# End-of-kernel drain: last softmax blocks transposed through DVE and DMA, job pacing over the last four blocks, and a new final collection and store for the last batch

A Trainium2 kernel in Tile, reviewed for correctness before it was run.

## The reference

~~~python
import numpy as np
import jax
import jax.numpy as jnp
def _softmax(x, axis=-1):
    return jax.nn.softmax(x, axis=axis)
def _gelu(x):
    return jax.nn.gelu(x, approximate=True)
def _silu(x):
    return jax.nn.silu(x)
def _sigmoid(x):
    return jax.nn.sigmoid(x)
def _layernorm(x, axis=-1, eps=1e-05):
    m = jnp.mean(x, axis=axis, keepdims=True)
    v = jnp.var(x, axis=axis, keepdims=True)
    return (x - m) / jnp.sqrt(v + eps)
def _scatter_add(tgt, idx, src, axis=0):
    return tgt.at[idx].add(src)
def _segment_sum(src, seg, n):
    return jax.ops.segment_sum(src, seg, n)
kernel_name = 'mk_prb_d1_jaxref_r8_0d6f52'
def setup_inputs(seed: int=0):
    np.random.seed(seed)
    _w = jnp.asarray
    def _L0_attn_setup():
        import jax, jax.numpy as jnp
        import numpy as np
        DIM_IN, DIM_K, DIM_V, N_QUERY = (128, 128, 128, 8)
        def _kaiming_uniform(key, shape):
            fan_in = shape[-2] if len(shape) > 1 else shape[-1]
            gain = 1.0 / np.sqrt(3.0)
            bound = gain * np.sqrt(3.0 / fan_in)
            return jax.random.uniform(key, shape, jnp.float32, -bound, bound)
        key = jax.random.key(seed)
        kx, kq, kk, kv, ko = jax.random.split(key, 5)
        x = jax.random.normal(kx, (4, 256, DIM_IN), dtype=jnp.float32)
        proj_q = _kaiming_uniform(kq, (N_QUERY, DIM_IN, DIM_K))
        proj_k = _kaiming_uniform(kk, (DIM_IN, DIM_K))
        proj_v = _kaiming_uniform(kv, (DIM_IN, DIM_V))
        proj_o = _kaiming_uniform(ko, (N_QUERY, DIM_IN, DIM_V))
        return {'x': x, 'proj_q': proj_q, 'proj_k': proj_k, 'proj_v': proj_v, 'proj_o': proj_o}
    _L0_attn_in = _L0_attn_setup()
    def _L0_ffn_setup():
        import jax, jax.numpy as jnp
        import numpy as np
        A, M, H = (4, 128, 128)
        E, N = (8, 512)
        key = jax.random.key(seed)
        kx, k1, k2 = jax.random.split(key, 3)
        x = jax.random.normal(kx, (A, M, H), dtype=jnp.float32)
        w1 = jax.random.normal(k1, (E, H, N), dtype=jnp.float32) * 0.02
        w2 = jax.random.normal(k2, (E, N, H), dtype=jnp.float32) * 0.02
        return {'x': x, 'w1': w1, 'w2': w2}
    _L0_ffn_in = _L0_ffn_setup()
    _d = {'L0_attn_x': _L0_attn_in['x'], 'L0_attn_proj_q': _L0_attn_in['proj_q'], 'L0_attn_proj_k': _L0_attn_in['proj_k'], 'L0_attn_proj_v': _L0_attn_in['proj_v'], 'L0_attn_proj_o': _L0_attn_in['proj_o'], 'L0_ffn_w1': _L0_ffn_in['w1'], 'L0_ffn_w2': _L0_ffn_in['w2']}
    _x0 = _d['L0_attn_x']
    _d['L0_attn_x'] = jax.random.normal(jax.random.fold_in(jax.random.key(seed), 1), (8, 1024, 128), dtype=_x0.dtype)
    del _x0
    return _d
def reference(L0_attn_x, L0_attn_proj_q, L0_attn_proj_k, L0_attn_proj_v, L0_attn_proj_o, L0_ffn_w1, L0_ffn_w2):
    def _L0_attn_ref(x, proj_q, proj_k, proj_v, proj_o):
        import jax, jax.numpy as jnp
        import numpy as np
        DIM_IN, DIM_K, DIM_V, N_QUERY = (128, 128, 128, 8)
        def _kaiming_uniform(key, shape):
            fan_in = shape[-2] if len(shape) > 1 else shape[-1]
            gain = 1.0 / np.sqrt(3.0)
            bound = gain * np.sqrt(3.0 / fan_in)
            return jax.random.uniform(key, shape, jnp.float32, -bound, bound)
        Q = jnp.einsum('bnd,hdk->bhnk', x, proj_q)
        K = jnp.einsum('bmd,dk->bmk', x, proj_k)
        V = jnp.einsum('bmd,dv->bmv', x, proj_v)
        logits = jnp.einsum('bhnk,bmk->bhnm', Q, K)
        weights = jax.nn.softmax(logits, axis=-1)
        O = jnp.einsum('bhnm,bmv->bhnv', weights, V)
        Y = jnp.einsum('bhnv,hdv->bnd', O, proj_o)
        return Y
    def _L0_ffn_ref(x, w1, w2):
        import jax, jax.numpy as jnp
        import numpy as np
        A, M, H = (4, 128, 128)
        E, N = (8, 512)
        mid = jnp.einsum('amh,ehn->aemn', x, w1)
        out = jnp.einsum('aemn,enh->amh', mid, w2)
        return out
    x = L0_attn_x
    xn = _layernorm(x, axis=-1)
    x = x + _L0_attn_ref(xn, L0_attn_proj_q, L0_attn_proj_k, L0_attn_proj_v, L0_attn_proj_o) + _L0_ffn_ref(xn, L0_ffn_w1, L0_ffn_w2)
    return x
_drawn_inputs = setup_inputs
def setup_inputs(seed=0):
    import zlib
    import numpy as np
    out = dict(_drawn_inputs(seed))
    spreads = {}
    factors = {}
    for name, (base, spread) in spreads.items():
        noise = np.random.default_rng([zlib.crc32(name.encode()), seed]).standard_normal(out[name].shape)
        drawn = base * np.exp(spread * noise) if base else spread * noise
        out[name] = jnp.asarray(drawn.astype(out[name].dtype))
    for name, factor in factors.items():
        out[name] = (out[name] * factor).astype(out[name].dtype)
    return out
~~~

## The kernel before

This version passed the check below.

~~~python
from contextlib import ExitStack
import concourse.bass as bass
import concourse.tile as tile
from concourse import act_sets, mybir
from concourse.bass import ts
from concourse.masks import make_identity
from concourse._compat import with_exitstack
F32 = mybir.dt.float32
AF = mybir.ActivationFunctionType
ALU = mybir.AluOpType
AX = mybir.AxisListType
PSUM = bass.MemoryType.PSUM
@with_exitstack
def kernel_body(
    ctx: ExitStack,
    tc: tile.TileContext,
    x: bass.AP,
    proj_q: bass.AP,
    proj_k: bass.AP,
    proj_v: bass.AP,
    proj_o: bass.AP,
    w1: bass.AP,
    w2: bass.AP,
    out: bass.AP,
):
    nc = tc.nc
    ctx.enter_context(tc.manual_schedule())
    P = 128
    HP = P // 2
    EPS = 1e-5
    EXP_AND_LN = [s.name for s in act_sets.SETS].index("natural_log_exp_and_others")
    B, S, D = x.shape
    H = proj_q.shape[0]
    NE, _, NF = w1.shape
    NB = S // P
    GN = 4
    GS = GN * P
    NFC = NF // P
    Q = 32
    NQ = P // Q
    HC = NB // 2
    assert D == P and S == 2 * GS and NB == 2 * GN and NF == GS and H == 2 * GN
    assert NE * NFC == 32 and 2 <= B <= 8
    NS = B * H * NB
    LAG = 12
    const = ctx.enter_context(tc.tile_pool(name="const", bufs=1))
    batch = ctx.enter_context(tc.tile_pool(name="batch", bufs=2))
    late = ctx.enter_context(tc.tile_pool(name="late", bufs=1))
    rows = ctx.enter_context(tc.tile_pool(name="rows", bufs=3))
    work = ctx.enter_context(tc.tile_pool(name="work", bufs=2))
    small = ctx.enter_context(tc.tile_pool(name="small", bufs=4))
    ps_sc = ctx.enter_context(tc.tile_pool(name="ps_sc", bufs=2, space=PSUM))
    ps_acc = ctx.enter_context(tc.tile_pool(name="ps_acc", bufs=1, space=PSUM))
    def blocks(t):
        return t.rearrange("p (c d) -> p c d", d=P)
    def slot(name):
        return ps_sc.tile([P, S], F32, tag="sc", name=name)
    banks, pwf = [0], []
    def bank(name):
        banks[0] = (banks[0] + 1) % (3 if pwf else 4)
        return ps_acc.tile([P, GS], F32, tag=f"acc{banks[0]}", name=name)
    xs, xns, xnTs, qTs, vfs = {}, {}, {}, {}, {}
    def chunked(t):
        return t.rearrange("(c p) d -> p c d", p=P)
    def rows_tile(name):
        return rows.tile([P, NB, D], F32, tag="rows", name=name)
    def load_rows(b):
        xns[b] = rows_tile(f"xn_{b}")
        nc.sync.dma_start(xns[b], chunked(x[b]))
    def row_pieces(t, b, parts):
        if b == 0:
            per = t.rearrange("(r c q) d -> r q c d", r=NQ, q=Q)
            return [(ts(r, Q), slice(0, NB), per[r]) for r in range(NQ)]
        n = NB // parts
        return [(slice(0, P), ts(i, n), chunked(t)[:, ts(i, n)]) for i in range(parts)]
    def load_x(b):
        xs[b] = late.tile([P, NB, D], F32, tag="x", name=f"x_{b}")
        for p, c, r in row_pieces(x[b], b, 1):
            nc.sync.dma_start(xs[b][p, c], r)
    def scratch(tag, size, pool=work, bufs=None):
        return pool.tile([P, size], F32, tag=tag, name=f"scratch_{tag}", bufs=bufs)
    TURNED = NQ * NB * Q * GN
    VF = GN * 7 * HC * HP
    s_q = scratch("turned", TURNED)
    wk, wq = s_q[:, :P], blocks(s_q[:, P : P + H * P])
    wkT = s_q[:, (H + 1) * P : (H + 2) * P]
    wqT = blocks(s_q[:, (H + 2) * P : (2 * H + 2) * P])
    wkqT = blocks(s_q[:, (H + 1) * P : (H + 3) * P])
    s_v = scratch("vf", VF, batch)
    wv, wo = s_v[:, :P], blocks(s_v[:, P : P + H * P])
    wvT = s_v[:, (H + 1) * P : (H + 2) * P]
    woT = blocks(s_v[:, (H + 2) * P : (2 * H + 2) * P])
    w1T = blocks(s_v[:, (2 * H + 2) * P : (2 * H + 2 + NE * NFC) * P])
    w1s = blocks(scratch("g1", TURNED, bufs=1))
    w2s = blocks(scratch("g0", TURNED))
    nc.scalar.dma_start(wk, proj_k)
    nc.scalar.dma_start(wq[:, :1], proj_q[:1].rearrange("h d k -> d h k"))
    x_0 = late.tile([P, NB, D], F32, tag="x", name="x_0")
    for i in range(2):
        nc.sync.dma_start(x_0[:, ts(i, GN)], chunked(x[0])[:, ts(i, GN)])
    nc.scalar.dma_start(wq[:, 1:], proj_q[1:].rearrange("h d k -> d h k"))
    nc.sync.dma_start(wv, proj_v)
    nc.sync.dma_start(
        w1s.rearrange("p (e c) x -> p e (c x)", e=NE), w1.rearrange("e h n -> h e n")
    )
    nc.sync.dma_start(wo, proj_o.rearrange("h d v -> d h v"))
    nc.sync.dma_start(
        w2s.rearrange("p (e c) h -> p e c h", e=NE), w2.rearrange("e (c p) h -> p e c h", p=P)
    )
    idle = late.tile([P, GS], F32, tag="diff", name="idle")
    nc.gpsimd.memset(idle, 0.0)
    ident = const.tile([P, P], F32, tag="ident", name="ident")
    make_identity(nc, ident)
    eps = const.tile([P, 1], F32, tag="eps", name="eps")
    nc.gpsimd.memset(eps, EPS)
    warm = const.tile([P, 1], F32, tag="warm", name="warm")
    nc.scalar.add_instruction(
        mybir.InstLoadActFuncSet(
            name=nc.get_next_instruction_name(), act_func_set_id=EXP_AND_LN, ins=[], outs=[]
        )
    )
    nc.scalar.activation(warm, eps, AF.Exp)
    lo, hi = slice(0, HP), slice(HP, P)
    wqk = const.tile([P, H, P], F32, tag="wqk", name="wqk")
    wvo = const.tile([P, H, P], F32, tag="wvo", name="wvo")
    wf = const.tile([P, P], F32, tag="wf", name="wf")
    moments = const.tile([P, B, NB, 2], F32, tag="moments", name="moments")
    rstd = const.tile([P, B, NB], F32, tag="rstd", name="rstd")
    def transposed(dst, srcs, name, copy):
        pt = blocks(bank(name))
        for c, src in enumerate(srcs):
            nc.tensor.transpose(pt[:, c, :], src, ident)
        copy(dst, pt[:, : len(srcs), :])
    def wqk_product(first, n):
        pt = blocks(bank(f"pwqk_{first}"))
        for c in range(n):
            nc.tensor.matmul(
                pt[:, c, :], lhsT=wqT[:, first + c, :], rhs=wkT, start=True, stop=True
            )
        nc.scalar.copy(wqk[:, first : first + n, :], pt[:, :n, :])
    def wvo_product(g):
        pt = bank(f"pwvo_{g}")
        nc.tensor.matmul(pt, lhsT=wvT, rhs=woT[:, ts(g, GN), :], start=True, stop=True)
        nc.scalar.copy(wvo[:, ts(g, GN), :], blocks(pt))
    def ffn_weights(k):
        if k == 0:
            pwf.append(ps_acc.tile([P, GS], F32, tag="acc3", name="pwf"))
        n = NE * NFC
        for i in range(8 * k, 8 * k + 8):
            nc.tensor.matmul(
                pwf[0][:, :P],
                lhsT=w1T[:, i, :],
                rhs=w2s[:, i, :],
                start=(i == 0),
                stop=(i == n - 1),
            )
        if k == 3:
            nc.scalar.copy(wf, pwf.pop()[:, :P])
    def row_stats(src, b, chunks):
        st = small.tile([P, len(chunks), 6], F32, tag="st", name=f"st_{b}_{chunks[0]}")
        for i, c in enumerate(chunks):
            nc.vector.bn_stats(st[:, i, :], src[:, c, :])
            nc.vector.bn_aggr(moments[:, b, c, :], st[:, i, :])
        rs = rstd[:, b, chunks[0] : chunks[-1] + 1]
        nc.scalar.activation(rs, moments[:, b, chunks[0] : chunks[-1] + 1, 1], AF.Ln, bias=eps)
        nc.scalar.activation(rs, rs, AF.Exp, scale=-0.5)
    def normalize(b, src, engine, chunks):
        for c in chunks:
            engine.tensor_scalar(
                xns[b][:, c, :],
                src[:, c, :],
                moments[:, b, c, 0:1],
                rstd[:, b, c : c + 1],
                ALU.subtract,
                ALU.mult,
            )
    turned_rows = {}
    def turn_rows(b):
        turned_rows[b] = rows_tile(f"xnt_{b}").rearrange("p a b -> p (a b)")
        nc.vector.transpose(
            turned_rows[b].rearrange("p (k c q) -> p c k q", k=NQ, q=Q),
            xns.pop(b).rearrange("p c (k q) -> p c k q", q=Q),
        )
    def move_quarters(dst, src, r):
        n = S // NQ
        for k in range(NQ):
            nc.sync.dma_start(dst[ts(k, Q), ts(r, n)], src[ts(r, Q), ts(k, n)])
    def move_rows(b, r):
        if r == 0:
            xnTs[b] = batch.tile([P, S], F32, tag="xnT", name=f"xnT_{b}")
        move_quarters(xnTs[b], turned_rows[b], r)
        if r == NQ - 1:
            del turned_rows[b]
    def xn_t(b, g=None, copy=nc.scalar.copy):
        if b not in xnTs:
            xnTs[b] = batch.tile([P, S], F32, tag="xnT", name=f"xnT_{b}")
        if g is None:
            pt, first, n = slot(f"pxn_{b}"), 0, NB
        else:
            pt, first, n = bank(f"pxn_{b}_{g}"), g * GN, GN
        for c in range(n):
            nc.tensor.transpose(pt[:, ts(c, P)], xns[b][:, first + c, :], ident)
        copy(xnTs[b][:, first * P : (first + n) * P], pt)
    def both_halves(dst, lhsT, rhs):
        for half in range(2):
            r = ts(half, HP)
            nc.tensor.matmul(dst[r], lhsT=lhsT[:, r], rhs=rhs, start=True, stop=True)
    def queries(u, g=None):
        b, h = divmod(u, H)
        if u not in qTs:
            qTs[u] = work.tile([P, S], F32, tag="qT", name=f"qT_{u}")
        if g is None:
            pq, cols = slot(f"pq_{u}"), (0, 1)
        else:
            pq, cols = bank(f"pq_{u}_{g}"), (g,)
        for k, c in enumerate(cols):
            both_halves(pq[:, ts(k, GS)], wqk[:, h, :], xnTs[b][:, ts(c, GS)])
        nc.scalar.copy(qTs[u][:, cols[0] * GS : (cols[-1] + 1) * GS], pq)
    def values(s, c):
        b, k = divmod(s, 2)
        if c == 0:
            vfs[s] = batch.tile([P, GN, 7, HC, HP], F32, tag="vf", name=f"vf_{s}")
        vf = vfs[s]
        if s == 0:
            pv = [bank(f"pv_{s}_{c}_{g}") for g in range(2)]
        else:
            both = slot(f"pv_{s}_{c}")
            pv = [both[:, ts(g, GS)] for g in range(2)]
        for g in range(2):
            both_halves(pv[g], xnTs[b][:, ts(c + g * HC, P)], wvo[:, ts(k, GN), :])
        v1, v2 = (t.rearrange("p (h j x) -> p h j x", h=GN, j=2) for t in pv)
        b11, b21, b22, t4, t1, t2, t3 = (vf[:, :, f, c] for f in range(7))
        b12 = t1
        nc.scalar.copy(vf[:, :, 0:5:4, c], v1)
        nc.scalar.copy(vf[:, :, 1:3, c], v2)
        nc.gpsimd.tensor_sub(t3, b22, b12)
        nc.gpsimd.tensor_sub(t1, b12, b11)
        nc.gpsimd.tensor_sub(t2, b22, t1)
        nc.gpsimd.tensor_sub(t4, b21, t2)
    sums, es, turned, g0s, g1s, f1s, f4s = {}, {}, {}, {}, {}, {}, {}
    def logits(i):
        u, n = divmod(i, NB)
        pl = slot(f"pl_{i}")
        for g in range(2):
            both_halves(
                pl[:, ts(g, GS)], qTs[u][:, ts(n, P)], xnTs[u // H][:, ts(g, GS)]
            )
        nmax = small.tile([P, 1], F32, tag="nmax", name=f"nmax_{i}")
        nc.vector.reduce_max(nmax, pl, AX.X, negate=True)
        sums[i] = small.tile([P, 1], F32, tag="sums", name=f"sums_{i}")
        es[i] = work.tile([P, S], F32, tag="e", name=f"e_{i}")
        nc.scalar.activation(es[i], pl, AF.Exp, bias=nmax, accum_out=sums[i])
    def divide(i):
        rinv = small.tile([P, 1], F32, tag="rinv", name=f"rinv_{i}")
        nc.vector.reciprocal(rinv, sums.pop(i))
        nc.scalar.mul(es[i], es[i], rinv)
    def weights_t_pe(i):
        k, j = divmod(i, GN)
        u = k // 2
        if j == 0:
            g1s[u] = work.tile([P, NQ, NB, GN, Q], F32, tag="turned", name=f"g1_{u}")
        e = es.pop(i)
        pt = slot(f"pe_{i}")
        for c in range(NB):
            nc.tensor.transpose(pt[:, ts(c, P)], e[:, ts(c, P)], ident)
        for a, copy in enumerate((nc.scalar.copy, nc.vector.tensor_copy)):
            copy(
                g1s[u][:, :, ts(a, HC), j].rearrange("p r c q -> p c r q"),
                pt[:, ts(a, GS)].rearrange("p (c r q) -> p c r q", c=HC, q=Q),
            )
    def weights_t(i):
        k, j = divmod(i, GN)
        if j == 0:
            turned[k] = work.tile([P, NQ, NB, GN, Q], F32, tag="turned", name=f"turned_{k}")
        nc.vector.transpose(
            turned[k].rearrange("p k c t q -> p c k t q")[:, :, :, j, :],
            es.pop(i).rearrange("p (c k q) -> p c k q", k=NQ, q=Q),
        )
        if j == GN - 1:
            move_blocks(k)
    def move_blocks(k):
        src = turned.pop(k)
        u, g = divmod(k, 2)
        dst = work.tile(
            [P, NQ, NB, GN, Q], F32, tag=f"g{g}", name=f"g{g}_{u}", bufs=2 - g
        )
        (g1s if g else g0s)[u] = dst
        for r in range(NQ):
            for d in range(NQ):
                nc.sync.dma_start(dst[ts(d, Q), r], src[ts(r, Q), d])
    def key_half(t, a):
        return t[:, :, ts(a, HC)].rearrange("p r c t q -> p r c (t q)")
    def form(name, u):
        return work.tile([P, NQ, HC, GN * Q], F32, tag="f", name=f"{name}_{u}")
    def sum_early(u):
        f1s[u] = form("f1", u)
        nc.gpsimd.tensor_add(f1s[u], key_half(g0s[u], 0), key_half(g0s[u], 1))
    def sums_late(u, engine):
        x1, x2 = key_half(g0s[u], 0), key_half(g0s[u], 1)
        y1, y2 = key_half(g1s[u], 0), key_half(g1s[u], 1)
        engine.tensor_sub(x1, y1, x1)
        engine.tensor_sub(x2, f1s[u], y1)
        f4s[u] = form("f4", u)
        engine.tensor_sub(f4s[u], y2, x2)
    accs = {}
    def pair(u, j):
        b, h = divmod(u, H)
        vf = vfs[u // GN]
        x1, x2 = key_half(g0s[u], 0), key_half(g0s[u], 1)
        if j < 2:
            acc, first, last = 3, 0, 1
            halves = ((x2, 3, j), (x2, 3, j + 2))
        else:
            acc, c = divmod(j - 2, HC)
            first, last = acc * HC + 2, acc * HC + 5
            if acc == 0:
                halves = ((key_half(g1s[u], 1), 1, c), (key_half(g1s[u], 0), 0, c))
            elif acc == 1:
                halves = ((x1, 6, c), (f1s[u], 4, c))
            else:
                halves = ((x2, 5, c), (f4s[u], 2, c))
        if h == 0 and j == first:
            accs[b, acc] = ps_acc.tile([P, GS], F32, tag=f"acc{acc}", name=f"acc{acc}_{b}")
        for half, (w, f, c) in enumerate(halves):
            nc.tensor.matmul(
                accs[b, acc][ts(half, HP)],
                lhsT=vf[:, u % GN, f, c, :],
                rhs=w[:, :, c, :],
                start=(h == 0 and j == first),
                stop=(h == H - 1 and j == last),
            )
    row_diffs, ends, ys, outs, pos = {}, {}, {}, {}, {}
    def row_diff(b):
        row_diffs[b] = late.tile([P, GS], F32, tag="diff", name=f"diff_{b}")
        nc.gpsimd.tensor_sub(row_diffs[b], xnTs[b][:, GS:], xnTs[b][:, :GS])
    def ffn(b, k):
        xn0, xn1 = xnTs[b][:, :GS], xnTs[b][:, GS:]
        terms = (
            ((0, lo, xn1), (1, hi, xn0)) if k == 0 else ((3, lo, xn0), (2, hi, row_diffs.pop(b)))
        )
        for acc, half, rows in terms:
            nc.tensor.matmul(
                accs[b, acc][half],
                lhsT=wf[:, half],
                rhs=rows.rearrange("d (t r q) -> d r t q", t=GN, q=Q),
                start=False,
                stop=False,
            )
    def in_order(t):
        return t.rearrange("p (r t q) -> p t r q", r=NQ, q=Q)
    def by_query(t):
        return t.rearrange("p (t r q) -> p t r q", t=GN, q=Q)
    def collect(b, n):
        if n == 0:
            tiles = [rows_tile(f"end{k}_{b}").rearrange("p a b -> p (a b)") for k in range(2)]
            ends[b] = [t[:, ts(k, GS)] for t in tiles for k in range(2)]
            ends[b].append(late.tile([P, GS], F32, tag="end", name=f"end_{b}"))
            ys[b] = tiles[1]
        p1, c1, y0, y1, c2 = (by_query(t) for t in ends[b])
        p4, p21, p75, p63 = ((b, k) for k in (3, 0, 1, 2))
        def top(k):
            return in_order(accs[k][lo])
        def bot(k):
            return in_order(accs[k][hi])
        add = nc.vector.tensor_add
        if n == 0:
            nc.scalar.copy(c1[lo], bot(p4))
        elif n == 1:
            add(c1[lo], top(p4), c1[lo])
            del accs[p4]
        elif n == 2:
            nc.scalar.copy(p1[hi], bot(p21))
            nc.scalar.copy(p1[lo], bot(p21))
        elif n == 3:
            add(c1[lo], bot(p21), c1[lo])
        elif n == 4:
            add(y1[lo], top(p21), p1[lo])
            del accs[p21]
        elif n == 5:
            add(c1[lo], top(p75), c1[lo])
        elif n == 6:
            add(c1[hi], bot(p75), p1[hi])
        elif n == 7:
            add(c2[hi], top(p75), c1[hi])
            del accs[p75]
        elif n == 8:
            add(y0[lo], top(p63), c1[lo])
        elif n == 9:
            add(y0[hi], top(p63), c2[hi])
        elif n == 10:
            add(y1[hi], bot(p63), c1[hi])
        elif n == 11:
            add(y1[hi], top(p63), y1[hi])
            del accs[p63]
    def turn_out(b):
        del ends[b]
        turned_rows[b] = rows_tile(f"yt_{b}").rearrange("p a b -> p (a b)")
        nc.vector.transpose(turned_rows[b], ys.pop(b))
    def move_out(b, r):
        if r == 0:
            outs[b] = rows_tile(f"out_{b}").rearrange("p a b -> p (a b)")
        n = S // NQ
        for k in range(NQ):
            nc.sync.dma_start(outs[b][ts(r, Q), ts(k, n)], turned_rows[b][ts(k, Q), ts(r, n)])
        if r == NQ - 1:
            del turned_rows[b]
    def finish(b):
        x_b = xs[b].rearrange("p c (k d) -> p c k d", k=NQ)
        y = outs.pop(b).rearrange("p (k c d) -> p c k d", k=NQ, d=Q)
        nc.gpsimd.tensor_add(x_b, y, x_b)
    def store(b):
        for p, c, r in row_pieces(out[b], b, 1):
            nc.sync.dma_start(r, xs[b][p, c])
        del xs[b]
    def rows_out_pe(b, g):
        if g == 0:
            pos[b] = slot(f"po_{b}")
        y = ends[b][2 + g]
        for c in range(GN):
            nc.tensor.transpose(pos[b][:, ts(g * GN + c, P)], y[:, ts(c, P)], ident)
    def finish_pe(b, g):
        c = ts(g, GN)
        nc.vector.tensor_add(xs[b][:, c], blocks(pos[b])[:, c], xs[b][:, c])
        nc.sync.dma_start(chunked(out[b])[:, c], xs[b][:, c])
    def one(t):
        return t.rearrange("p (c x) -> p c x", c=1)
    def w1_part(k):
        copy = nc.vector.tensor_copy if k % 2 else nc.scalar.copy
        transposed(w1T[:, ts(k, GN)], [w1s[:, GN * k + c] for c in range(GN)], f"pw1_{k}", copy)
    def wq_part(first, last):
        transposed(
            wqT[:, first:last], [wq[:, h] for h in range(first, last)], f"pwq_{first}", nc.scalar.copy
        )
    def wo_part(g):
        heads = range(g * GN, (g + 1) * GN)
        transposed(woT[:, ts(g, GN)], [wo[:, h] for h in heads], f"pwo_{g}", nc.scalar.copy)
    CA, CB = range(GN), range(GN, NB)
    def keep_clock(*widths):
        for n in widths:
            nc.tensor.matmul(
                pidle[:, :n], lhsT=idle[:, :P], rhs=idle[:, :n], start=True, stop=True
            )
    pidle = slot("pidle")
    keep_clock(GS)
    transposed(wkqT, [wk, wq[:, 0]], "pwk", nc.scalar.copy)
    keep_clock(P, P)
    row_stats(x_0, 0, CA)
    wqk_product(0, 1)
    keep_clock(P)
    xns[0] = rows_tile("xn_0")
    normalize(0, x_0, nc.vector, CA)
    xn_t(0, 0)
    row_stats(x_0, 0, CB)
    queries(0, 0)
    normalize(0, x_0, nc.vector, CB)
    xn_t(0, 1, nc.vector.tensor_copy)
    early = {
        0: [lambda: queries(0, 1), lambda: wq_part(1, 5), lambda: wq_part(5, 8)],
        1: [lambda: wqk_product(1, 4), lambda: wqk_product(5, 3)],
        2: [
            lambda: queries(1, 0),
            lambda: transposed(one(wvT), [wv], "pwv", nc.scalar.copy),
            lambda: wo_part(0),
        ],
        3: [lambda: queries(1, 1), lambda: wvo_product(0), lambda: wo_part(1)],
        4: [lambda: w1_part(0), lambda: w1_part(1), lambda: values(0, 0)],
        5: [lambda: w1_part(2), lambda: w1_part(3), lambda: values(0, 1)],
        6: [lambda: w1_part(4), lambda: w1_part(5), lambda: values(0, 2)],
        7: [lambda: w1_part(6), lambda: w1_part(7), lambda: values(0, 3)],
        8: [lambda: wvo_product(1), lambda: ffn_weights(0)],
        9: [lambda: ffn_weights(1)],
        10: [lambda: ffn_weights(2)],
        11: [lambda: ffn_weights(3)],
    }
    PAIRS = (2, 2, 1, 2)
    COLLECT = {0: [0], 2: [1], 3: [2, 3], 4: [4], 6: [5], 7: [6, 7, 8], 8: [9], 10: [10], 11: [11]}
    FIRST_ROWS = 4
    ROWS = {
        0: load_rows,
        4: lambda b: row_stats(xns[b], b, range(0, 3)),
        8: lambda b: row_stats(xns[b], b, range(3, 6)),
        12: lambda b: row_stats(xns[b], b, range(6, 8)),
        13: lambda b: normalize(b, xns[b], nc.gpsimd, CA),
        15: lambda b: normalize(b, xns[b], nc.gpsimd, CB),
    }
    jobs = []
    for u in range(B * H):
        jobs.extend((pair, u, j) for j in range(14))
        if u % H == H // 2:
            jobs.extend((ffn, u // H, k) for k in range(2))
    jobs.reverse()
    for i in range(NS + LAG):
        m = i % GN
        if i < NS:
            logits(i)
        for task in early.get(i, ()):
            task()
        if 0 <= i - 1 < NS - GN:
            weights_t(i - 1)
        if i < NS:
            divide(i)
        v, n = divmod(i - LAG, NB)
        if n == 6 and 0 <= v + 1 < B * H:
            sum_early(v + 1)
        if i >= LAG:
            for _ in range(min(PAIRS[m] + (n == 0 and v % H == H // 2 + 1) * 2, len(jobs))):
                job, *args = jobs.pop()
                job(*args)
            if n == 0 and v < B * H:
                sums_late(v, nc.gpsimd if v + 1 < B * H else nc.vector)
        if NS - GN <= i - 1 < NS:
            weights_t_pe(i - 1)
        if i % NB == 0 and i > 0 and i // NB + 1 < B * H:
            queries(i // NB + 1)
        if i % NB == GN and i >= LAG:
            s, r = divmod(i + 20, 32)
            if s < 2 * B:
                values(s, r // NB)
        if i == 4:
            load_x(0)
        for b in range(1, B):
            r = i - FIRST_ROWS if b == 1 else i - (b - 2) * H * NB - 44
            if r in ROWS:
                ROWS[r](b)
            r = i - 20 if b == 1 else i - (b - 1) * H * NB
            if b == B - 1:
                if r == 3:
                    xn_t(b)
            elif r in (0, 4, 8, 12):
                if r == 0:
                    turn_rows(b)
                move_rows(b, r // 4)
        b, r = divmod(i - 23, H * NB)
        if r == 0 and b < B:
            row_diff(b)
        b, r = divmod(i - 69, H * NB)
        if 0 <= b < B and (b < B - 1 or r < 7):
            for n in COLLECT.get(r, ()):
                collect(b, n)
            if r in (15, 19, 23, 27):
                if r == 15:
                    turn_out(b)
                move_out(b, (r - 15) // 4)
            elif r == 36:
                finish(b)
            elif r == 39:
                store(b)
            elif r == 43:
                load_x(b + 1)
    b = B - 1
    for n in (6, 7, 8, 9):
        collect(b, n)
    rows_out_pe(b, 0)
    for n in (10, 11):
        collect(b, n)
    rows_out_pe(b, 1)
    for g in range(2):
        finish_pe(b, g)
    del xs[b], pos[b], ends[b], ys[b]
    assert not jobs and not ends and not xs and not es
_INS = [
    "L0_attn_x",
    "L0_attn_proj_q",
    "L0_attn_proj_k",
    "L0_attn_proj_v",
    "L0_attn_proj_o",
    "L0_ffn_w1",
    "L0_ffn_w2",
]
_OUTS = [((8, 1024, 128), "float32")]
def kernel(**inputs):
    import numpy as _np
    import concourse.bacc as _bacc
    import concourse.tile as _tile
    from concourse import mybir as _mybir
    from concourse.bass_utils import run_bass_kernel_spmd as _run
    nc = _bacc.Bacc("TRN2", target_bir_lowering=False, num_devices=1)
    arrays, args = {}, []
    for name in _INS:
        a = _np.ascontiguousarray(inputs[name])
        arrays[f"in_{name}_dram"] = a
        args.append(nc.dram_tensor(f"in_{name}_dram", a.shape, _mybir.dt.from_np(a.dtype), kind="ExternalInput").ap())
    for i, (shape, dtype) in enumerate(_OUTS):
        dt = _mybir.dt.from_np(_np.dtype(dtype))
        args.append(nc.dram_tensor(f"out_{i}_dram", shape, dt, kind="ExternalOutput").ap())
    with _tile.TileContext(nc) as tc:
        kernel_body(tc, *args)
    r = _run(nc, [arrays], core_ids=[0])
    got = tuple(r.results[0][f"out_{i}_dram"] for i in range(len(_OUTS)))
    return got[0]
~~~

## The change

The change replaces the TensorE transposes of the last four softmax blocks with the DVE-plus-DMA route used everywhere else. It parks the last moved group in a free `vf` slot and splits those moves over two queues. The main loop now ends at `NS`, issues fewer pair jobs over its last four trips, and leaves the final unit to `last_rows`. That function collects each accumulator as soon as its matmuls finish, postpones one acc3 job through a separate `f2s` tile, and folds acc3 into the output with an accumulating matmul against `fold`.

~~~diff
--- before.py
+++ after.py
@@ -123,8 +123,11 @@
     lo, hi = slice(0, HP), slice(HP, P)
     wqk = const.tile([P, H, P], F32, tag="wqk", name="wqk")
     wvo = const.tile([P, H, P], F32, tag="wvo", name="wvo")
     wf = const.tile([P, P], F32, tag="wf", name="wf")
+    fold = const.tile([P, HP], F32, tag="fold", name="fold")
+    for half in (lo, hi):
+        nc.gpsimd.tensor_copy(fold[half], ident[half, half])
     moments = const.tile([P, B, NB, 2], F32, tag="moments", name="moments")
     rstd = const.tile([P, B, NB], F32, tag="rstd", name="rstd")
     def transposed(dst, srcs, name, copy):
         pt = blocks(bank(name))
@@ -236,9 +239,9 @@
         nc.gpsimd.tensor_sub(t3, b22, b12)
         nc.gpsimd.tensor_sub(t1, b12, b11)
         nc.gpsimd.tensor_sub(t2, b22, t1)
         nc.gpsimd.tensor_sub(t4, b21, t2)
-    sums, es, turned, g0s, g1s, f1s, f4s = {}, {}, {}, {}, {}, {}, {}
+    sums, es, turned, g0s, g1s, f1s, f2s, f4s = {}, {}, {}, {}, {}, {}, {}, {}
     def logits(i):
         u, n = divmod(i, NB)
         pl = slot(f"pl_{i}")
         for g in range(2):
@@ -253,22 +256,8 @@
     def divide(i):
         rinv = small.tile([P, 1], F32, tag="rinv", name=f"rinv_{i}")
         nc.vector.reciprocal(rinv, sums.pop(i))
         nc.scalar.mul(es[i], es[i], rinv)
-    def weights_t_pe(i):
-        k, j = divmod(i, GN)
-        u = k // 2
-        if j == 0:
-            g1s[u] = work.tile([P, NQ, NB, GN, Q], F32, tag="turned", name=f"g1_{u}")
-        e = es.pop(i)
-        pt = slot(f"pe_{i}")
-        for c in range(NB):
-            nc.tensor.transpose(pt[:, ts(c, P)], e[:, ts(c, P)], ident)
-        for a, copy in enumerate((nc.scalar.copy, nc.vector.tensor_copy)):
-            copy(
-                g1s[u][:, :, ts(a, HC), j].rearrange("p r c q -> p c r q"),
-                pt[:, ts(a, GS)].rearrange("p (c r q) -> p c r q", c=HC, q=Q),
-            )
     def weights_t(i):
         k, j = divmod(i, GN)
         if j == 0:
             turned[k] = work.tile([P, NQ, NB, GN, Q], F32, tag="turned", name=f"turned_{k}")
@@ -280,15 +269,22 @@
             move_blocks(k)
     def move_blocks(k):
         src = turned.pop(k)
         u, g = divmod(k, 2)
-        dst = work.tile(
-            [P, NQ, NB, GN, Q], F32, tag=f"g{g}", name=f"g{g}_{u}", bufs=2 - g
-        )
+        queues = (nc.sync,)
+        if k < 2 * B * H - 1:
+            dst = work.tile(
+                [P, NQ, NB, GN, Q], F32, tag=f"g{g}", name=f"g{g}_{u}", bufs=2 - g
+            )
+        else:
+            queues = nc.scalar, nc.sync
+            dst = scratch("vf", VF, batch)[:, :TURNED].rearrange(
+                "p (r c t q) -> p r c t q", r=NQ, c=NB, q=Q
+            )
         (g1s if g else g0s)[u] = dst
         for r in range(NQ):
             for d in range(NQ):
-                nc.sync.dma_start(dst[ts(d, Q), r], src[ts(r, Q), d])
+                queues[d % len(queues)].dma_start(dst[ts(d, Q), r], src[ts(r, Q), d])
     def key_half(t, a):
         return t[:, :, ts(a, HC)].rearrange("p r c t q -> p r c (t q)")
     def form(name, u):
         return work.tile([P, NQ, HC, GN * Q], F32, tag="f", name=f"{name}_{u}")
@@ -297,12 +293,17 @@
         nc.gpsimd.tensor_add(f1s[u], key_half(g0s[u], 0), key_half(g0s[u], 1))
     def sums_late(u, engine):
         x1, x2 = key_half(g0s[u], 0), key_half(g0s[u], 1)
         y1, y2 = key_half(g1s[u], 0), key_half(g1s[u], 1)
+        f2s[u] = x2
+        if u == B * H - 1:
+            f2s[u] = scratch("g0", TURNED)[:, : TURNED // 2].rearrange(
+                "p (r c x) -> p r c x", r=NQ, c=HC
+            )
         engine.tensor_sub(x1, y1, x1)
-        engine.tensor_sub(x2, f1s[u], y1)
+        engine.tensor_sub(f2s[u], f1s[u], y1)
         f4s[u] = form("f4", u)
-        engine.tensor_sub(f4s[u], y2, x2)
+        engine.tensor_sub(f4s[u], y2, f2s[u])
     accs = {}
     def pair(u, j):
         b, h = divmod(u, H)
         vf = vfs[u // GN]
@@ -317,9 +318,9 @@
                 halves = ((key_half(g1s[u], 1), 1, c), (key_half(g1s[u], 0), 0, c))
             elif acc == 1:
                 halves = ((x1, 6, c), (f1s[u], 4, c))
             else:
-                halves = ((x2, 5, c), (f4s[u], 2, c))
+                halves = ((f2s[u], 5, c), (f4s[u], 2, c))
         if h == 0 and j == first:
             accs[b, acc] = ps_acc.tile([P, GS], F32, tag=f"acc{acc}", name=f"acc{acc}_{b}")
         for half, (w, f, c) in enumerate(halves):
             nc.tensor.matmul(
@@ -328,9 +329,9 @@
                 rhs=w[:, :, c, :],
                 start=(h == 0 and j == first),
                 stop=(h == H - 1 and j == last),
             )
-    row_diffs, ends, ys, outs, pos = {}, {}, {}, {}, {}
+    row_diffs, ends, ys, outs = {}, {}, {}, {}
     def row_diff(b):
         row_diffs[b] = late.tile([P, GS], F32, tag="diff", name=f"diff_{b}")
         nc.gpsimd.tensor_sub(row_diffs[b], xnTs[b][:, GS:], xnTs[b][:, :GS])
     def ffn(b, k):
@@ -411,18 +412,56 @@
     def store(b):
         for p, c, r in row_pieces(out[b], b, 1):
             nc.sync.dma_start(r, xs[b][p, c])
         del xs[b]
-    def rows_out_pe(b, g):
-        if g == 0:
-            pos[b] = slot(f"po_{b}")
-        y = ends[b][2 + g]
-        for c in range(GN):
-            nc.tensor.transpose(pos[b][:, ts(g * GN + c, P)], y[:, ts(c, P)], ident)
-    def finish_pe(b, g):
-        c = ts(g, GN)
-        nc.vector.tensor_add(xs[b][:, c], blocks(pos[b])[:, c], xs[b][:, c])
-        nc.sync.dma_start(chunked(out[b])[:, c], xs[b][:, c])
+    def last_rows(b, jobs):
+        add = nc.vector.tensor_add
+        tiles = [rows_tile(f"end{k}_{b}").rearrange("p a b -> p (a b)") for k in range(2)]
+        p1, c1, y0, y1 = (by_query(t[:, ts(k, GS)]) for t in tiles for k in range(2))
+        c2 = by_query(late.tile([P, GS], F32, tag="end", name=f"end_{b}"))
+        d4 = late.tile([P, GS], F32, tag="diff", name=f"d4_{b}")
+        def top(k):
+            return in_order(accs[b, k][lo])
+        def bot(k):
+            return in_order(accs[b, k][hi])
+        def run(first, last):
+            for job, *args in jobs[first:last]:
+                job(*args)
+        run(0, 1)
+        run(2, 6)
+        nc.scalar.copy(p1[lo], bot(0))
+        nc.scalar.copy(p1[hi], bot(0))
+        add(y1[lo], top(0), p1[lo])
+        run(6, 10)
+        add(c1[lo], top(1), p1[lo])
+        add(c1[hi], bot(1), p1[hi])
+        add(c2[hi], top(1), c1[hi])
+        run(10, 14)
+        add(y0[hi], top(2), c2[hi])
+        add(y0[lo], top(2), c1[lo])
+        add(y1[hi], bot(2), c1[hi])
+        add(y1[hi], top(2), y1[hi])
+        run(1, 2)
+        nc.scalar.copy(by_query(d4), in_order(accs[b, 3]))
+        po = slot(f"po_{b}")
+        ys = tiles[1]
+        for c in range(NB):
+            x_rows = c < GN
+            nc.tensor.matmul(
+                po[:, ts(c, P)], lhsT=ys[:, ts(c, P)], rhs=ident, start=True, stop=not x_rows
+            )
+            if x_rows:
+                nc.tensor.matmul(
+                    po[:, c * P : c * P + HP],
+                    lhsT=d4[:, ts(c, P)],
+                    rhs=fold,
+                    start=False,
+                    stop=True,
+                )
+        for g, queue in enumerate((nc.sync, nc.scalar)):
+            c = ts(g, GN)
+            add(xs[b][:, c], blocks(po)[:, c], xs[b][:, c])
+            queue.dma_start(chunked(out[b])[:, c], xs[b][:, c])
     def one(t):
         return t.rearrange("p (c x) -> p c x", c=1)
     def w1_part(k):
         copy = nc.vector.tensor_copy if k % 2 else nc.scalar.copy
@@ -488,29 +527,26 @@
         jobs.extend((pair, u, j) for j in range(14))
         if u % H == H // 2:
             jobs.extend((ffn, u // H, k) for k in range(2))
     jobs.reverse()
-    for i in range(NS + LAG):
+    for i in range(NS):
         m = i % GN
-        if i < NS:
-            logits(i)
+        logits(i)
         for task in early.get(i, ()):
             task()
-        if 0 <= i - 1 < NS - GN:
+        if 0 <= i - 1:
             weights_t(i - 1)
-        if i < NS:
-            divide(i)
+        divide(i)
         v, n = divmod(i - LAG, NB)
-        if n == 6 and 0 <= v + 1 < B * H:
+        if n == 6 and v + 1 >= 0:
             sum_early(v + 1)
         if i >= LAG:
-            for _ in range(min(PAIRS[m] + (n == 0 and v % H == H // 2 + 1) * 2, len(jobs))):
+            pairs = PAIRS[m] if i < NS - GN else 1
+            for _ in range(pairs + (n == 0 and v % H == H // 2 + 1) * 2):
                 job, *args = jobs.pop()
                 job(*args)
-            if n == 0 and v < B * H:
-                sums_late(v, nc.gpsimd if v + 1 < B * H else nc.vector)
-        if NS - GN <= i - 1 < NS:
-            weights_t_pe(i - 1)
+            if n == 0:
+                sums_late(v, nc.gpsimd)
         if i % NB == 0 and i > 0 and i // NB + 1 < B * H:
             queries(i // NB + 1)
         if i % NB == GN and i >= LAG:
             s, r = divmod(i + 20, 32)
@@ -533,9 +569,9 @@
         b, r = divmod(i - 23, H * NB)
         if r == 0 and b < B:
             row_diff(b)
         b, r = divmod(i - 69, H * NB)
-        if 0 <= b < B and (b < B - 1 or r < 7):
+        if 0 <= b:
             for n in COLLECT.get(r, ()):
                 collect(b, n)
             if r in (15, 19, 23, 27):
                 if r == 15:
@@ -546,19 +582,17 @@
             elif r == 39:
                 store(b)
             elif r == 43:
                 load_x(b + 1)
-    b = B - 1
-    for n in (6, 7, 8, 9):
-        collect(b, n)
-    rows_out_pe(b, 0)
-    for n in (10, 11):
-        collect(b, n)
-    rows_out_pe(b, 1)
-    for g in range(2):
-        finish_pe(b, g)
-    del xs[b], pos[b], ends[b], ys[b]
-    assert not jobs and not ends and not xs and not es
+    weights_t(NS - 1)
+    sum_early(B * H - 1)
+    while len(jobs) > 14:
+        job, *args = jobs.pop()
+        job(*args)
+    sums_late(B * H - 1, nc.vector)
+    last_rows(B - 1, jobs[::-1])
+    del xs[B - 1]
+    assert not ends and not xs and not es
 _INS = [
     "L0_attn_x",
     "L0_attn_proj_q",
     "L0_attn_proj_k",
~~~

## The check

The check is the build for the chip, then a run in the instruction-level simulator with its race detector on. The run must end, and the outputs must be finite and agree with the reference within bounds. The ways it can end:

A. it passes
B. a data race: two accesses to the same memory (SBUF, PSUM or DRAM) that nothing orders, a PSUM bank conflict among them
C. a semaphore race: a wait that different increments can meet, or an increment or clear that is not ordered with a wait and can change what the wait sees
D. deadlock or hang: instructions wait on each other for ever, whether the build finds the cycle, the simulator stops, or the run times out
E. NaN or inf turns up in an output or on the way
F. wrong values: finite, but they differ from the reference by more than the check allows
G. a read of memory that was never written or still holds another tile's data, or an access out of bounds
H. the build refuses the kernel: no space, an operand or instruction that the hardware rules do not allow, or a check of the builder such as low-precision accumulation
I. the chip stops the program with an error

## The review, before the run

**Job counts.** The list holds 64·14 + 8·2 = 912 jobs. Trips 12..507 pop 124·7 = 868, plus 16 extras (v = 5, 13, …, 61). That makes 884, which is exactly units 0..61 with every ffn job. Trips 508..511 pop one each, so 24 remain. The `while` pops 10 and `last_rows` gets the 14 jobs of unit 63 in order. The totals are right.

**Least trusted: trip 508.** Here `divmod(508 - 12, 8)` is (62, 0), so `sums_late(62, nc.gpsimd)` runs in this trip. `pair(u, 0)` and `pair(u, 1)` both read the original `x2 = key_half(g0s[u], 1)`. `sums_late` overwrites it with `engine.tensor_sub(f2s[u], f1s[u], y1)`, because `f2s[u]` is `x2` for every unit except 63.

The old pacing popped `PAIRS[0]` = 2 jobs at n == 0, so both reads came first. The new line `pairs = PAIRS[m] if i < NS - GN else 1` gives 1 at i = 508. Only `pair(62, 0)` precedes the overwrite; `pair(62, 1)` is popped at i = 509.

Tile orders that matmul after the GpSimd write, so there is no race. It simply multiplies t4 by x1 + x2 − y1 instead of x2, for key chunks 1 and 3. Unit 63 is protected by its separate `f2s` tile; unit 62 is not.

**Size of the error.** It is t4·(x1 − y1) over two key chunks, in acc3 of batch 7. It reaches features 0..63 of the first 512 rows, which is 32768 outputs. Logits have a standard deviation near 3.8, so the softmax is peaked. t4 has a standard deviation near 0.67. The error is about 0.2 rms, with single values near 1, against outputs of about 1.1. That is far beyond fp32 rounding, and finite.

**`f` slots (second doubt).** `sum_early(63)` is written before `pair(62, 4..13)`. With two `f` slots, `f1_63` must wait for `f1_62`, still read by `pair(62, 6..9)`. Those PE jobs need nothing from `f1_63`, so per-engine order resolves it. A strict global order under `manual_schedule` would deadlock at build.

**Other slots.**
- `scratch("vf", …)` takes the slot of `vfs[14]`, whose last readers (unit 59) are already issued; `vfs[15]` stays.
- `g0_63` follows the last reads of `g0_61`. The `f2s` scratch follows all of unit 62.
- `d4` reuses `diff` after `ffn(7, 1)` at i = 500. The `rows` tiles of batch 6 are finished by `finish(6)` at i = 489.
- `load_x(7)` is at i = 496, so `xs[7]` exists.

**SBUF.** Large tiles sum to 210688 bytes per partition before small tiles; `fold` adds 256. With 32-byte padding this is about 211.8 KB against about 212,800 bytes. It fits but is tight.

**PSUM.** `po` uses one two-bank slot. Each c < 4 runs start, then a fold matmul with `start=False`, then the next start. The PSUM page of the Trainium skill says a start clears bits over the bank but not data. Since c finishes before c+1 starts, the sums survive. Closing a group on only 64 of its 128 columns is new here, a small risk. acc0, acc1 and acc2 are read after their last job; acc3 after `run(1, 2)`.

**Algebra of `last_rows`.** It matches `collect` term by term; acc3 enters only y0[lo]. `fold` is two stacked 64×64 identities, so it adds `d4` rows n and n+64 into features 0..63 for c < 4. Query order matches through `by_query` and `in_order`.

**Initialisation and layouts.** The sixteen moves fill the whole destination, and the (r c t q) view is 4·8·4·32 = 4096. Only `c2[hi]` is written and read. No unwritten read was found.

Chances: A 6%, B 2%, C 1%, D 13%, E 1%, F 69%, G 3%, H 4%, I 1%.
Forecast: F.

## The result

The version gave wrong values.

~~~text
output 0 (8, 1024, 128): relative error 3.235e-02 (under 2e-2 is asked for); farthest at (7, 12, 18): -0.4685509204864502 for 1.413658618927002
~~~

## The repair

A later version passed the same check. Against the failing version:

~~~diff
--- before.py
+++ after.py
@@ -512,6 +512,7 @@
         11: [lambda: ffn_weights(3)],
     }
     PAIRS = (2, 2, 1, 2)
+    PAIRS_LAST = (2, 1, 1, 0)
     COLLECT = {0: [0], 2: [1], 3: [2, 3], 4: [4], 6: [5], 7: [6, 7, 8], 8: [9], 10: [10], 11: [11]}
     FIRST_ROWS = 4
     ROWS = {
@@ -540,7 +541,7 @@
         if n == 6 and v + 1 >= 0:
             sum_early(v + 1)
         if i >= LAG:
-            pairs = PAIRS[m] if i < NS - GN else 1
+            pairs = (PAIRS if i < NS - GN else PAIRS_LAST)[m]
             for _ in range(pairs + (n == 0 and v % H == H // 2 + 1) * 2):
                 job, *args = jobs.pop()
                 job(*args)
~~~

## Which parts matter

Each of these was run through the same check:

- only the part of the repair at lines 515 to 515 (from `COLLECT = {0: [0], 2: [1], 3: [2, 3], 4: [4], 6: [5], 7: [6, 7, 8], 8:`) of the failing version: gave wrong values, as before

## Why

The fault is the new pacing line `pairs = PAIRS[m] if i < NS - GN else 1`, at a trip where the number of pops decides which version of a tile a matmul reads.

`pair(u, 0)` and `pair(u, 1)` read the original `x2`, that is `key_half(g0s[u], 1)`, through `halves = ((x2, 3, j), (x2, 3, j + 2))`. For every unit except the last, `sums_late` sets `f2s[u] = x2` and then overwrites those bytes with `engine.tensor_sub(f2s[u], f1s[u], y1)`. Both jobs must therefore be issued before `sums_late(u, …)`.

`NS` is 8·8·8 = 512. Up to and including trip 507 the loop pops 124·7 = 868 jobs plus 16 extras, 884 in all. Those are the 62·14 pair jobs of units 0 to 61 and all 16 ffn jobs, so the next job is `pair(62, 0)`.

Trip 508 has `divmod(508 - 12, 8)` = (62, 0), and `NS - GN` is 508, so the new branch gives one pop. Only `pair(62, 0)` runs, and then `if n == 0:` runs `sums_late(62, nc.gpsimd)`. `pair(62, 1)` is popped at trip 509 and reads x1 + x2 − y1 instead of x2. The old code popped `PAIRS[0]` = 2 at that trip.

Code order makes the matmul a reader of the new data, so the accesses are ordered and no race is reported. The tile has been written, so no uninitialised read occurs either. The result is finite and wrong.

The error added is t4·(x1 − y1) at chunk indices 1 and 3 within a key half, in acc3 of batch 7. In `last_rows` that accumulator goes to `d4`, and the `fold` matmul adds it to features 0 to 63 of output chunks `c < GN`, rows 0 to 511. The tool's farthest point, (7, 12, 18), lies in that region. Its two values differ by about 1.88.

That region is 32768 of 1048576 outputs, one in 32. If the metric is a root-mean-square ratio over the whole output, the review's estimates of 0.2 and 1.1 give about 0.2·√(1/32)/1.1 ≈ 0.032, close to the reported 3.235e-02. The metric itself is not shown.

The repair pops `PAIRS_LAST = (2, 1, 1, 0)` over the last four trips. The entry that cures is the first: at trip 508 both readers of `x2` are issued before `sums_late(62, …)`. The data dependence is put right, so this is a cure and not a silencing.

The other entries, 1, 1 and 0, only keep the four-trip total at four, as in the failing version. The 24 jobs left, the ten popped by `while len(jobs) > 14:` and the 14 handed to `last_rows` stay the same.

The part run alone only defines the table, which nothing then uses, and it gave wrong values as before. The edit of the `pairs` line is therefore needed as well. That edit alone would name an undefined table; not run.

Giving unit 62 its own `f2s` tile would also keep `x2` intact if space allowed; not run. Whether the last entry must be 0 is not settled: `(2, 1, 1, 1)` would leave 23 jobs and the `while` would pop nine; not run.

The rest of the change, including the `fold` matmul, the DVE and DMA route for the last blocks and the scratch tiles for unit 63, was left untouched by the repair and passed with it.

## On a chip

A chip should give wrong values in the same region, with no error raised by this fault, since which version of `x2` the matmul reads is fixed by the code order and the waits derived from it, not by timing. This rests on the code; nothing was run on a chip.

## The review in hindsight

The review named the fault, its trip and its effect. The deciding step was counting jobs up to trip 507 and then setting the pop count beside the overwrite: "Only `pair(62, 0)` precedes the overwrite; `pair(62, 1)` is popped at i = 509." It also saw that the separate `f2s` tile covers unit 63 and not unit 62, and the region it predicted contains the tool's farthest point.

One soft spot is the size argument. "That is far beyond fp32 rounding" measures against rounding, while the check allowed 2e-2 and the result was 3.235e-02, a margin of only about 1.6. That bound was not printed before the run, but spreading its own 0.2 over one output in 32 would have shown that a root-mean-square ratio over the whole output could be as low as about 0.03. The "single values near 1" was also low, as the farthest difference is about 1.88.

The 13% for D rested on the `f` slots. The run reached the comparison of outputs, so that order of `sum_early(63)` before the later jobs of unit 62 does not deadlock here.

## What to carry to other kernels

When a job queue's pacing is changed, count the pops up to every in-place overwrite and check that each reader of the old value has been popped by then. A matching total says nothing about this: the failing pacing and the repaired one both pop four jobs over the last four trips. Automatic ordering turns such a slip into an ordered read of the wrong version, so the race detector has nothing to report; in this run it was the comparison with the reference that showed it.
